# A change to a kernel

A Trainium2 kernel in raw Bass. Each change is traced through the code before it is run; then its result is given, and at the end why.

## The inputs

From the reference program:

~~~python
kernel_name = 'mk_xattn_ffn_d2_seqx_r4_22eaa5'
~~~

The reference program's inputs, by name, type and shape:

~~~text
x: float32 [4, 1024, 256]
ctx_1024: float32 [4, 77, 256]
mask_1x1xSxS2_fk1: float32 [1, 1, 1024, 77]
mask_Bx1xSxS2_bk1: bool [4, 1, 1024, 77]
L0_xattn_wq_w: float32 [256, 256]
L0_xattn_wq_b: float32 [256]
L0_xattn_wk_w: float32 [256, 256]
L0_xattn_wk_b: float32 [256]
L0_xattn_wv_w: float32 [256, 256]
L0_xattn_wv_b: float32 [256]
L0_xattn_wo_w: float32 [256, 256]
L0_xattn_wo_b: float32 [256]
L0_ffn_router: float32 [256, 8]
L0_ffn_experts_gate: float32 [8, 256, 128]
L0_ffn_experts_up: float32 [8, 256, 128]
L0_ffn_experts_down: float32 [8, 128, 256]
L0_ffn_shared_gate: float32 [256, 256]
L0_ffn_shared_up: float32 [256, 256]
L0_ffn_shared_down: float32 [256, 256]
L1_xattn_Wq: float32 [256, 256]
L1_xattn_bq: float32 [256]
L1_xattn_Wk: float32 [256, 256]
L1_xattn_bk: float32 [256]
L1_xattn_Wv: float32 [256, 256]
L1_xattn_bv: float32 [256]
L1_xattn_Wo: float32 [256, 256]
L1_xattn_bo: float32 [256]
L1_ffn_ln1_g: float32 [256]
L1_ffn_ln1_b: float32 [256]
L1_ffn_w1: float32 [1024, 256]
L1_ffn_b1: float32 [1024]
L1_ffn_ln2_g: float32 [1024]
L1_ffn_ln2_b: float32 [1024]
L1_ffn_w2: float32 [256, 1024]
L1_ffn_b2: float32 [256]
~~~

## The kernel

This version passes the check below. Parts that the changes do not touch are left out, as marked.

~~~python
from contextlib import ExitStack
import numpy as np
import concourse.bass as bass
from concourse import mybir
F32 = mybir.dt.float32
F32R = mybir.dt.float32r
BF16 = mybir.dt.bfloat16
U8 = mybir.dt.uint8
ALU = mybir.AluOpType
ACT = mybir.ActivationFunctionType
AX = mybir.AxisListType
P = 128
B, SQ, D = 4, 1024, 256
SK = 77
HEADS, DH = 16, 16
G = D // P
HG = HEADS // G
T = B * SQ // P
TB = SQ // P
CK = -(-HG * SK // P)
LASTK = HG * SK - (CK - 1) * P
QH = P // 4
PAIRS = HG // 2
NE, TOPK, DE, DS = 8, 2, 128, 256
CH = NE + DS // P
ST = 4
NG = T // ST
GW = ST * P
ROW = D + 2 * NE
TOKENS = T * P
REGION = TOKENS
NQ = TOPK * TOKENS // GW + NE - 1
WC = 2 * G * D + 2 * D
PIECE, RAW, SPLIT_FROM = 512, 4, 8
PIECES = CH + CH // 2
# ... lines 36 to 41 stand in the diff
HUGE = 3e38
MAGIC = 1.5 * 2.0 ** 23
# ... lines 44 to 49 left out
def count(eng, sem, n):
    if n > 0:
        eng.wait_ge(sem, n)
def lay_out_steps(step, lead, lag=0):
    for t in range(-lead, T + lag):
        step(t, t % 2, lambda k: 0 <= t + k < T)
def run_steps(eng, step, lead, lag=0):
    first, last = lag, T - lead
# ... lines 58 to 66 left out
def run_quads(eng, step):
    lead, lag = 2, 1
    some = lambda q: lambda k: 0 <= q + k < NQ
    for q in range(-lead, lag):
        step(q, q // 2, q % 2, some(q))
    pairs = (NQ - lead - lag) // 2
    with eng.Fori(0, pairs) as i:
        for u in range(2):
# ... lines 75 to 99 stand in the diff
    act.wait_ge(s_v, n + 1)
# ... lines 101 to 108 stand in the diff
    dve.tensor_tensor(v, v, rs, ALU.mult).then_inc(s_f, 1)
    dve.wait_ge(s_f, 5 * n + 2)
    dve.tensor_scalar(v, v, -0.5, 1.5, ALU.mult, ALU.add).then_inc(s_f, 1)
    dve.wait_ge(s_f, 5 * n + 3)
# ... lines 113 to 118 stand in the diff
    s = ctx.enter_context(nc.semaphore(name))
    sb["spent"].append(s.num)
# ... lines 121 to 129 left out
def mixed_rows(dram, a, first, n):
    at = 1 + a * TOKENS + first * P
    return dram["mixed"][at:at + n * P, :].rearrange("(t p) d -> p t d", p=P)
# ... lines 133 to 137 left out
def keys_phase(nc, dram, sb):
    with ExitStack() as ctx:
        sem = lambda n: taken(ctx, nc, sb, n + sb["tag"])
        sbt = lambda n, s, d=F32: ctx.enter_context(nc.sbuf_tensor(n + sb["tag"], s, d))
        s_c, s_masks = sem("const_step"), sem("masks")
        s_bn, s_var, s_y, s_f = (sem(n) for n in ("tile_stats", "variance", "inv_root", "factor_step"))
        st = sbt("tile_st", [P, TB, 6])
        vr, yr = sbt("var", [P, TB]), sbt("root", [P, TB])
        s_kt, s_kc, s_rep, s_v, s_vb, s_m, s_bvb, s_bo = (sem(n) for n in (
            "kT_ps", "kT_sb", "ctx_rep", "v_ps", "vbd", "mask_step", "bv_cols", "bo_ps"))
        rep = [sbt(f"rep{i}", [P, G, CK * P]) for i in range(2)]
        kt = sbt("kt", [P, G, B * SK])
        bvb = sbt("bvb", [P, G, P])
        pst = lambda n, s: ctx.enter_context(nc.psum_tensor(n + sb["tag"], s, F32))
# ... lines 152 to 158 left out
        first = slice(0, TB)
# ... lines 160 to 304 left out
def attention_phase(nc, dram, sb, layer):
    tag = sb["tag"]
    spent, sb["spent"] = sb["spent"] if layer else [], [] if layer else sb["spent"]
    with ExitStack() as ctx:
        sem = lambda n: taken(ctx, nc, sb, n + tag)
        sbt = lambda n, s, d=F32: ctx.enter_context(nc.sbuf_tensor(n + tag, s, d))
        pst = lambda n, s, d=F32: ctx.enter_context(nc.psum_tensor(n + tag, s, d))
        (early_st, early_mv, variances, roots, factor_step, padded, logged, refined, normed, xt_ps, xt_sb, q_ps, q_sb, scored, masked, maxed, shifted, exped, pt_ps, pt_sb,
# ... lines 313 to 318 stand in the diff
        J = -(-len(chunks) // 4)
        pair = lambda n, s: [sbt(f"{n}{i}", s) for i in range(2)]
        turned = sb["sx"][1][:].rearrange("p j d -> p (j d)")
        xn, xt = ([turned[:, (2 * n + i) * D:(2 * n + i + 1) * D] for i in range(2)] for n in range(2))
        q, ot, rc = (pair(n, [P, D]) for n in ("q", "ot", "rc"))
        rf = sbt("rf", [P, D])
        sm = pair("sm", [P, G, NS])
        mx = pair("mx", [P, G, HG])
        pr = pair("pr", [P, G, CK * P])
        if layer == 0:
# ... lines 329 to 335 stand in the diff
        pS = pst("pS", [P, 4, 512])
        pT = pst("pT", [P, 2, 512])
        joined = sem("joined")
        if layer == 1:
# ... lines 340 to 359 stand in the diff
        def ahead(t):
            if layer == 0:
                n, many = (TB + 2 * (t + 4), 2) if t < 0 else (2 * TB + t, 1)
# ... lines 363 to 369 stand in the diff
        def _(sp):
            if layer == 0:
                rows = lambda ap: ap.rearrange("(k p) n -> p k n", p=P)
                sp.dma_start(sb["rt"][:], rows(dram["rt"])).then_inc(sb["moe_in"], 16)
                sp.dma_start(sb["aw"][1][:], rows(dram["aw"][1])).then_inc(sb["att_in"][1], 16)
# ... lines 375 to 377 left out
                for n in range(max(ZEROINGS, PIECES)):
# ... lines 379 to 382 left out
                    if n < ZEROINGS:
                        sp.wait_ge(added, n + 1)
                        sp.dma_start(dram["slots"][n * blocks * GW:(n + 1) * blocks * GW, :]
                                     .rearrange("(n p j) d -> p n (j d)", p=P, j=ST),
                                     sb["sx"][0][:].rearrange("p (a j) d -> p a (j d)", a=1).broadcast_to([P, blocks, ST * ROW])
                                     ).then_inc(sb["zeroed"], 16)
                sp.wait_ge(sb["zeroed"], 16 * ZEROINGS)
# ... lines 390 to 396 stand in the diff
                    sp.dma_start(sb[name][:], dram[name].broadcast_to(list(sb[name].shape))).then_inc(sb["mlp_in"], 16)
        @block.gpsimd
        def _(pool):
# ... lines 400 to 408 left out
            def bias(t):
# ... lines 410 to 415 left out
            def step(t, u, has):
                if has(1):
                    shift(t + 1, 1 - u, 0)
                    shift(t + 1, 1 - u, 1)
                    bias(t + 1)
                if layer == 0 and 0 <= t - SPLIT_FROM < PIECES:
                    residue(t - SPLIT_FROM)
            def join(half):
                own = slice(half * ST, (half + 1) * ST)
                for a in range(TOPK):
                    if half == 0 and a == 0:
                        pool.wait_ge(y_in, 16 * TOPK)
                    if a > 0:
# ... lines 429 to 434 stand in the diff
                    if t in (-3, -2):
                        join(t + 3)
# ... lines 437 to 442 stand in the diff
            def turn_x(t, u):
                pe.wait_ge(normed, t + 1)
                count(pe, xt_sb, t)
                count(pe, q_sb, t)
                for k in range(G):
                    mm = pe.transpose(pA[:, k * P:(k + 1) * P], xn[u][:, k * P:(k + 1) * P], sb["ident"][:])
                mm.then_inc(xt_ps, 1)
# ... lines 450 to 505 left out
            def step(t, u, has):
                if has(0):
                    turn_p(t, u, 0)
                    turn_p(t, u, 1)
                if has(2):
                    queries(t + 2, u)
                if has(0):
                    turn_p(t, u, 2)
                if has(-1):
                    project(t - 1, 1 - u)
                if layer == 1 and t == TOTAL:
                    pe.wait_ge(q_sb, t + 3)
                    total()
                if has(3):
                    turn_x(t + 3, 1 - u)
                if has(2):
                    scores(t + 2, u)
                if has(0):
                    weigh(t, u)
            lay_out_steps(step, 4, 1)
        @block.scalar
# ... lines 527 to 533 stand in the diff
            def xt_out(t, u):
                act.wait_ge(xt_ps, t + 1)
                count(act, q_ps, t - 1)
                act.activation(xt[u], pA[:, 0:D], ACT.Copy).then_inc(xt_sb, 1)
            def exp(t, u, g):
                act.wait_ge(shifted, G * t + g + 1)
                if g == 0:
                    count(act, pt_ps, J * (t - 1))
                act.activation(pr[u][:, g, 0:NS], sm[u][:, g, :], ACT.Exp).then_inc(exped, 1)
            def pt_out(t, u, j):
# ... lines 544 to 549 stand in the diff
            def inverse(t, u):
# ... lines 551 to 553 left out
                act.activation(rc[u][:], rc[u][:], ACT.Exp, scale=-1.0).then_inc(recips, 1)
# ... lines 555 to 557 left out
            def step(t, u, has):
                if has(-1):
                    inverse(t - 1, 1 - u)
                if layer == 0 and 0 <= t - SPLIT_FROM < PIECES:
                    round_weights(t - SPLIT_FROM)
                if has(0):
                    pt_out(t, u, 0)
                    pt_out(t, u, 1)
                    pt_out(t, u, 2)
                if has(1):
                    exp(t + 1, 1 - u, 0)
                if has(3):
                    xt_out(t + 3, 1 - u)
                if has(1):
# ... lines 572 to 584 stand in the diff
                            act.activation(rounded[n], raw[n], ACT.Abs, accum_out=rowsum[:, n:n + 1]).then_inc(s_abs, 1)
# ... lines 586 to 591 left out
        def _(dve):
# ... lines 593 to 620 left out
            def add(t):
                dve.wait_ge(projected, t + 1)
                dve.wait_ge(biased, t + 1)
                dve.tensor_tensor(X[:, t, :], pO[:, 0:D], X[:, t, :], ALU.add).then_inc(added, 1)
            def stats(t, u):
                dve.wait_ge(added, t + 1)
# ... lines 627 to 633 stand in the diff
                for a in range(TOPK):
                    if a > 0:
                        dve.wait_ge(s_m, 1 + a)
                    of = X[:, ST:TB, :].rearrange("p t d -> p (t d)")
                    dve.tensor_tensor(of, of, sb["rep"][a][:, 0:ST * D], ALU.add).then_inc(s_m, 1)
# ... lines 639 to 657 left out
                dve.tensor_scalar(sb["wsi"][:], pA[:, 0:2], 1.0 / (HID * D), 1e-5, ALU.mult, ALU.max).then_inc(s_q, 1)
                dve.wait_ge(s_q, 1)
                dve.reciprocal(wsc[:], sb["wsi"][:]).then_inc(s_q, 1)
            def quantise(t):
                for n in range(2):
                    if t == SCALES[n]:
                        dve.wait_ge(s_q, 2)
                        dve.tensor_scalar(raw[n], raw[n], wsc[:, n:n + 1], 1.0, ALU.mult, ALU.min).then_inc(s_q, 1)
# ... lines 666 to 683 stand in the diff
                    refine(t - 1, 1 - u)
                    normalise(t - 1, 1 - u)
                if has(2):
                    q_out(t + 2, u)
                if has(1):
                    largest(t + 1, 1 - u, 1)
                if has(-1):
                    add(t - 1)
                if layer == 1 and t == TOTAL:
                    scales()
                if has(2):
                    mask(t + 2, u, 0)
                if has(-1):
                    stats(t - 1, 1 - u)
                if has(2):
                    mask(t + 2, u, 1)
                if has(-1):
# ... lines 701 to 706 stand in the diff
def moe_phase(nc, dram, sb):
    tag = sb["tag"]
    spent, sb["spent"] = sb["spent"], []
    with ExitStack() as ctx:
        sem = lambda n: taken(ctx, nc, sb, n + tag)
        sbt = lambda n, s, d=F32: ctx.enter_context(nc.sbuf_tensor(n + tag, s, d))
        pst = lambda n, s, d=F32: ctx.enter_context(nc.psum_tensor(n + tag, s, d))
# ... lines 714 to 718 left out
        (q_turned, q_high, q_low, q_meta, m_step, q_wg, q_wd, q_gated, q_silued, q_mixed, q_hh, q_hl, q_down, q_out,
         ys_free, rows_free) = (sem(n) for n in (
             "q_turned", "q_high", "q_low", "q_meta", "m_step", "q_wg", "q_wd", "q_gated", "q_silued", "q_mixed",
             "q_hh", "q_hl", "q_down", "q_out", "ys_free", "rows_free"))
# ... lines 723 to 729 stand in the diff
        flat_w = W[:].rearrange("p c w -> p (c w)")
        pair = lambda n, s, d=F32: [sbt(f"{n}{i}", s, d) for i in range(2)]
        vr, yr = sbt("var", [P, T]), sbt("root", [P, T])
# ... lines 733 to 750 left out
        owner, offset = sbt("owner", [P, NQ]), sbt("offset", [P, NQ])
# ... lines 752 to 758 left out
        rep = sb["rep"]
# ... lines 760 to 762 left out
        vf, yf, st = sbt("var_first", [P, ST]), sbt("root_first", [P, ST]), sbt("st", [P, ST, 6])
# ... lines 764 to 771 left out
        first = slice(0, ST)
        block = ctx.enter_context(nc.Block())
        X = sb["x"][:].rearrange("p t d -> p (t d)")
# ... lines 775 to 979 left out
            def step(q, h, u, has):
                if has(2):
                    quad_turn(q + 2, h + 1, u)
                if has(1):
                    quad_gate_up(q + 1, 1 - u)
                if has(0):
                    quad_down(q, u)
# ... lines 987 to 1078 left out
            def step(q, h, u, has):
                if has(0):
                    quad_hh(q, u)
                if has(2):
                    quad_high(q + 2, u, 0)
                    quad_high(q + 2, u, 1)
                    gate_up_weights(q + 2, u)
                if has(1):
                    down_weights(q + 1, 1 - u)
                    quad_silu(q + 1, 1 - u)
# ... lines 1089 to 1093 left out
        def _(dve):
# ... lines 1095 to 1298 left out
            def step(q, h, u, has):
                if has(-1):
                    quad_out(q - 1, 1 - u)
                if has(0):
                    quad_hl(q, u)
                if has(2):
                    quad_low(q + 2, u, 0)
                    quad_low(q + 2, u, 1)
                    meta(q + 2, h + 1, u)
                if has(1):
                    quad_product(q + 1, 1 - u)
# ... lines 1310 to 1316 left out
            for t in range(ST):
                last = dve.bn_stats(st[:, t, :], sb["x"][:, t, :])
            last.then_inc(s_bn, 1)
            dve.wait_ge(s_bn, 1)
            for t in range(ST):
                last = dve.bn_aggr(sb["mv"][:, t, :], st[:, t, :])
            last.then_inc(s_bn, 1)
            dve.wait_ge(s_bn, 2)
            variance(dve, sb, first, vf[:], s_var)
            factors(dve, sb, first, vf[:], yf[:], 0, s_y, s_f)
def mlp_phase(nc, dram, sb):
    with ExitStack() as ctx:
# ... lines 1329 to 1346 stand in the diff
        se = [sbt(f"se{i}", [P, 8]) for i in range(2)]
        sc = [sbt(f"sc{i}", [P, 8]) for i in range(2)]
        half = sbt("half", [P, 1])
# ... lines 1350 to 1363 stand in the diff
                sp.wait_ge(y_ok, t + 1)
                sp.dma_start(out[t * P:(t + 1) * P, :], tile(t)).then_inc(stored, 16)
# ... lines 1366 to 1507 stand in the diff
                dve.wait_ge(rooted, t + 1)
                dve.wait_ge(centred, t + 1)
                dve.scalar_tensor_tensor(hn[u][:], hn[u][:], col(se[u], 4), sb["c2"][:],
                                         ALU.mult, ALU.add).then_inc(affine, 1)
# ... lines 1512 to 1571 stand in the diff
        dram["slots"] = nc.dram_tensor("slots", (NE * REGION, ROW), F32).ap()
        dram["mixed"] = nc.dram_tensor("mixed", (1 + TOPK * TOKENS + 2 * GW, D), F32).ap()
        def keep(name, shape, dt=F32):
            sb[name] = ctx.enter_context(nc.sbuf_tensor(name, shape, dt))
# ... lines 1576 to 1590 left out
        keep("ctx", [P, G, B * SK])
        keep("m1", [P, T, SK], U8)
        keep("wsi", [P, 2])
        for name in ("m0_in", "moe_in", "mlp_in", "w_in", "zeros_ok", "zeroed", "split_high", "split_low", "stored"):
# ... lines 1595 to 1600 stand in the diff
        for name in ("aw", "bqkv", "bo"):
            sb[name] = [None, None]
        def attention_weights(stack, layer):
            for name, shape in (("aw", [P, G, 4 * D]), ("bqkv", [P, 3, G]), ("bo", [P, D])):
                sb[name][layer] = stack.enter_context(nc.sbuf_tensor(f"{name}{layer}", shape, F32))
# ... lines 1606 to 1620 left out
        sb["rep"] = [ctx.enter_context(nc.sbuf_tensor(f"rep{i}", [P, G * CK * P], F32)) for i in range(2)]
        sb["sx"] = [ctx.enter_context(nc.sbuf_tensor(f"sx{i}", [P, ST, ROW], F32)) for i in range(2)]
        sb["y_in"] = [ctx.enter_context(nc.semaphore(f"first_in{n}")) for n in range(2)]
# ... lines 1624 to 1627 left out
        with ExitStack() as first:
            attention_weights(first, 0)
            attention(0)
        sb["tag"] = "_f0"
        moe_phase(nc, dram, sb)
# ... lines 1633 to 1638 stand in the diff
        mlp_phase(nc, dram, sb)
def kernel(**inputs):
# ... lines 1641 to 1643 left out
    keep = {
# ... lines 1645 to 1665 left out
    arrays, dram = {}, {}
    for name, v in keep.items():
        arrays[name + "_in"] = np.ascontiguousarray(v)
        dram[name] = nc.dram_tensor(name + "_in", v.shape, mybir.dt.from_np(v.dtype), kind="ExternalInput").ap()
    dram["out"] = nc.dram_tensor("out_x", (B, SQ, D), F32, kind="ExternalOutput").ap()
    for name in ("aw", "bqkv", "bo"):
        dram[name] = [dram[name + "0"], dram[name + "1"]]
    build(nc, dram)
    return run_bass_kernel_spmd(nc, [arrays], core_ids=[0]).results[0]["out_x"]
~~~

## The check

Each version is built for the chip and then run in the instruction-level simulator with its race detector on. The run must end, and the outputs must be finite and agree with the reference within bounds. A version can fail by a data race, a semaphore race, a deadlock, NaN or inf, wrong values, a read of memory that it has not written, or a refusal by the build. The simulator fills memory that was never written with NaN and refuses most reads of bytes that still belong to an earlier tile.

## Change 1, to the kernel above

~~~diff
--- before.py
+++ after.py
@@ -36,6 +36,8 @@
 ZEROINGS = 16
 HID = 1024
 KH = HID // P
+QUAD = 4
+XT = T - TB
 MLP_ROWS = ("g1", "c1", "b1", "g2", "c2", "b2")
 EPS = 1e-5
 NEG = -1e9
@@ -75,25 +77,6 @@
             step(2 * i + (lag + u), i + u, (lag + u) % 2, lambda k: True)
     for q in range(lag + 2 * pairs, NQ + lag):
         step(q, q // 2, q % 2, some(q))
-NORM_STEPS = 8
-def norm_variance(dve, sb, r, s_r):
-    dve.tensor_scalar(r[:, 0, :], sb["mv"][:, :, 1], EPS, None, ALU.add).then_inc(s_r, 1)
-def norm_root(act, r, s_r, s_sd):
-    act.wait_ge(s_r, 1)
-    act.activation(r[:, 1, :], r[:, 0, :], ACT.Sqrt).then_inc(s_sd, 1)
-def norm_factors(dve, sb, r, s_r, s_sd):
-    v, s, y = r[:, 0, :], r[:, 1, :], r[:, 2, :]
-    dve.wait_ge(s_sd, 1)
-    steps = [lambda: dve.reciprocal(y, s),
-             lambda: dve.tensor_tensor(s, y, y, ALU.mult),
-             lambda: dve.tensor_tensor(s, s, v, ALU.mult),
-             lambda: dve.tensor_scalar(s, s, -0.5, 1.5, ALU.mult, ALU.add),
-             lambda: dve.tensor_tensor(sb["rs"][:], y, s, ALU.mult),
-             lambda: dve.tensor_tensor(v, sb["mv"][:, :, 0], sb["rs"][:], ALU.mult),
-             lambda: dve.tensor_scalar(sb["nm"][:], v, -1.0, None, ALU.mult)]
-    for n, step in enumerate(steps):
-        step().then_inc(s_r, 1)
-        dve.wait_ge(s_r, n + 2)
 def variance(dve, sb, tiles, v, s_v):
     dve.tensor_scalar(v, sb["mv"][:, tiles, 1], EPS, None, ALU.add).then_inc(s_v, 1)
 def inverse_root(act, v, y, n, s_v, s_y):
@@ -101,8 +84,8 @@
     act.activation(y, v, ACT.Ln).then_inc(s_y, 1)
     act.wait_ge(s_y, 2 * n + 1)
     act.activation(y, y, ACT.Exp, scale=-0.5).then_inc(s_y, 1)
-def factors(dve, sb, tiles, v, y, n, s_y, s_f):
-    rs, nm = sb["rs"][:, tiles], sb["nm"][:, tiles]
+def factors(dve, sb, tiles, v, y, n, s_y, s_f, to=("rs", "nm")):
+    rs, nm = sb[to[0]][:, tiles], sb[to[1]][:, tiles]
     dve.wait_ge(s_y, 2 * n + 2)
     dve.tensor_tensor(rs, y, y, ALU.mult).then_inc(s_f, 1)
     dve.wait_ge(s_f, 5 * n + 1)
@@ -113,6 +96,29 @@
     dve.tensor_tensor(rs, y, v, ALU.mult).then_inc(s_f, 1)
     dve.wait_ge(s_f, 5 * n + 4)
     dve.scalar_tensor_tensor(nm, sb["mv"][:, tiles, 0], -1.0, rs, ALU.mult, ALU.mult).then_inc(s_f, 1)
+def norm_x(act, sb, t, done):
+    act.activation(sb["ha"][:, t, :], sb["x"][:, t, :], ACT.Identity, scale=sb["rs_x"][:, t:t + 1],
+                   bias=sb["nm_x"][:, t:t + 1]).then_inc(done, 1)
+def affine_x(pool, sb, t, n, step, biased):
+    tile = sb["ha"][:, t, :]
+    pool.tensor_tensor(tile, tile, sb["g1"][:], ALU.mult).then_inc(step, 1)
+    pool.tensor_tensor(sb["x"][:, t, :], sb["x"][:, t, :], sb["b2"][:], ALU.add).then_inc(biased, 1)
+    pool.wait_ge(step, 2 * n + 1)
+    pool.tensor_tensor(tile, tile, sb["c1"][:], ALU.add).then_inc(step, 1)
+def largest_x(dve, sb, first, n, done):
+    dve.tensor_reduce(sb["sa"][:, 0, first:first + n], sb["ha"][:, first:first + n, :], AX.X, ALU.max,
+                      apply_absolute_value=True).then_inc(done, 1)
+def unit_x(dve, sb, of, done):
+    dve.tensor_scalar(sb["sa"][:, 1, of], sb["sa"][:, 0, of], sb["clip"][:, 0:1], 1.0 / 127.0, ALU.max,
+                      ALU.mult).then_inc(done, 1)
+def inverse_x(dve, sb, of, done):
+    dve.reciprocal(sb["sa"][:, 2, of], sb["sa"][:, 1, of]).then_inc(done, 1)
+def round_x(pool, sb, t, done):
+    tile = sb["ha"][:, t, :]
+    pool.tensor_scalar(tile, tile, sb["sa"][:, 2, t:t + 1], MAGIC, ALU.mult, ALU.add).then_inc(done, 1)
+def diagonal(pool, sb, t, done):
+    pool.tensor_scalar(sb["dg"][t % 2][:], sb["ident"][:], sb["sa"][:, 2, t:t + 1], 1.0, ALU.mult,
+                       ALU.mult).then_inc(done, 1)
 def first_pair(c):
     return min(max(c - 1, 0), PAIRS - 2)
 def taken(ctx, nc, sb, name):
@@ -313,6 +319,9 @@
          weighed, recips, o_norm, projected, biased, added, stated) = (sem(n) for n in (
              "early_st", "early_mv", "variances", "roots", "factor_step", "padded", "logged", "refined", "normed", "xt_ps", "xt_sb", "q_ps", "q_sb", "scored", "masked", "maxed", "shifted",
              "exped", "pt_ps", "pt_sb", "weighed", "recips", "o_norm", "projected", "biased", "added", "stated"))
+        if layer == 1:
+            (gathered, x_normed, x_step, x_biased, rows_ok, x_max, x_unit, x_inverse, x_round, x_diag) = (sem(n) for n in (
+                "gathered", "x_normed", "x_step", "x_biased", "rows_ok", "x_max", "x_unit", "x_inverse", "x_round", "x_diag"))
         NS = HG * SK
         HS = NS // 2
         chunks = [(g, c) for g in range(G) for c in range(CK)]
@@ -329,7 +338,7 @@
             spare = sb["V1"][:].rearrange("p b g c w -> p (b g c w)").rearrange("p (u n w) -> p u n w", u=2, w=P)
             pt = [spare[:, i, :, :] for i in range(2)]
         else:
-            pt = [buffer[:] for buffer in pair("pt", [P, G * CK, P])]
+            pt = [buffer[:].rearrange("p (n w) -> p n w", w=P) for buffer in sb["rep"]]
         st = pair("st", [P, 6])
         pA = pst("pA", [P, 512])
         pO = pst("pO", [P, 512])
@@ -340,20 +349,28 @@
             s_m, s_abs, s_tot, s_q, s_clip, y_in = (sem(n) for n in (
                 "first_step", "abs_sums", "abs_total", "quant_step", "clipped", "y_in"))
             rowsum, wsc = sbt("w_rowsum", [P, 2]), sbt("w_scale", [P, 2])
-            yb = [sbt(f"yb{a}", [P, TB, D]) for a in range(TOPK)]
+            yb = [sb["ha"][:, a * TB:(a + 1) * TB, :] for a in range(TOPK)]
             raw = [sb[n][:].rearrange("p k n -> p (k n)") for n in ("w1", "w2")]
             rounded = [sb[n][:].rearrange("p k n -> p (k n)") for n in ("q1", "q2")]
             ABS, TOTAL, SCALES, CLIPS, ROUNDS = (4, 5), 7, (11, 12), (13, 14), (16, 18)
+            ROWS = 8
         block = ctx.enter_context(nc.Block())
         aw, bqkv, bo = sb["aw"][layer], sb["bqkv"][layer], sb["bo"][layer]
         X, K, V, sel, MV = sb["x"], sb["K"], sb["V"], sb["sel"], sb["mv"]
         batch = lambda b: slice(b * TB, (b + 1) * TB)
+        own_norm, mlp_norm = ("rs", "nm"), ("rs_x", "nm_x")
         if layer == 0:
-            turns = [(batch(b), 0 if b == 1 else TB * (b - 1)) for b in range(1, B)]
+            turns = [(batch(b), 0 if b == 1 else TB * (b - 1), own_norm) for b in range(1, B)]
         else:
-            turns = [(slice(ST, TB), -3)] + [(batch(b), TB * b - 5) for b in range(1, B)]
-        turned_by = lambda t: sum(1 for of, _ in turns if of.start <= t)
+            turns = [(slice(ST, TB), -3, own_norm)] + [(batch(b), TB * b - 5, own_norm) for b in range(1, B)]
+            turns += [(batch(b), TB * (b + 1) + 1, mlp_norm) for b in range(B - 1)]
+            turns.sort(key=lambda turn: turn[1])
+        turned_by = lambda t, to: max([n + 1 for n, (of, _, what) in enumerate(turns) if what == to and of.start <= t],
+                                      default=0)
         FIRST = turns[0][0].start
+        def normed_at(t):
+            when = lambda n: n + TB + 3 if n < XT - 4 else T - 1 + (n - XT + 4) // 2
+            return [n for n in range(XT) if when(n) == t]
         vr = [sbt(f"var{b}", [P, TB]) for b in range(len(turns))]
         yr = [sbt(f"root{b}", [P, TB]) for b in range(len(turns))]
         early = sbt("early", [P, T, 6])
@@ -363,7 +380,8 @@
                 return [n + i for i in range(many) if n + i < T]
             if t == -4:
                 return list(range(ST, TB))
-            return [of.start + 2 * (t - turn + ST) + i for of, turn in turns[1:] if turn - ST <= t < turn for i in range(2)]
+            return [of.start + 2 * (t - turn + ST) + i for of, turn, what in turns[1:]
+                    if what == own_norm and turn - ST <= t < turn for i in range(2)]
         of_chunks = lambda j: range(4 * j, min(4 * j + 4, len(chunks)))
         rounds = [[(h + r, h) for h in range(PAIRS)] for r in range(2)]
         @block.sync
@@ -390,7 +408,7 @@
             else:
                 rows = lambda ap: ap.rearrange("(k p) n -> p k n", p=P)
                 for a in range(TOPK):
-                    sp.dma_start(yb[a][:], mixed_rows(dram, a, TB, TB)).then_inc(y_in, 16)
+                    sp.dma_start(yb[a], mixed_rows(dram, a, TB, TB)).then_inc(y_in, 16)
                 for name in ("w1", "w2"):
                     sp.dma_start(sb[name][:], rows(dram[name])).then_inc(sb["w_in"], 16)
                 for name in MLP_ROWS:
@@ -429,6 +447,29 @@
                         pool.wait_ge(joined, TOPK * half + a)
                     pool.tensor_tensor(X[:, TB:2 * TB, :][:, own, :], X[:, TB:2 * TB, :][:, own, :], yb[a][:, own, :],
                                        ALU.add).then_inc(joined, 1)
+            def rows_of(t):
+                if t == ROWS:
+                    pool.wait_ge(sb["mlp_in"], 16 * len(MLP_ROWS))
+                    pool.wait_ge(s_q, 2)
+                    pool.tensor_scalar(sb["clip"][:], sb["wsi"][:], 1e-5, None, ALU.mult).then_inc(rows_ok, 1)
+                for n, (name, at) in enumerate((("g1", ROWS), ("c1", ROWS), ("g2", ROWS + 1), ("c2", ROWS + 2))):
+                    if t == at:
+                        pool.tensor_scalar(sb[name][:], sb[name][:], sb["wsi"][:, n // 2:n // 2 + 1], None,
+                                           ALU.mult).then_inc(rows_ok, 1)
+            def for_mlp(t):
+                rows_of(t)
+                for n in normed_at(t - 1) + (normed_at(t) if t == T else []):
+                    if n == 0:
+                        pool.wait_ge(rows_ok, 3)
+                    pool.wait_ge(x_normed, n + 1)
+                    affine_x(pool, sb, n, n, x_step, x_biased)
+                if t >= T - 1:
+                    pool.wait_ge(x_inverse, 1)
+                    for n in (0, 1) if t == T - 1 else (2, 3):
+                        round_x(pool, sb, n, x_round)
+                    if t == T:
+                        for n in (0, 1):
+                            diagonal(pool, sb, n, x_diag)
             def with_results(t, u, has):
                 step(t, u, has)
                 if layer == 1:
@@ -437,6 +478,7 @@
                     for b, a, when in ((2, 0, 0), (3, 0, 1), (2, 1, 3), (3, 1, 5)):
                         if t == when:
                             fetch(pool, dram, sb, b, a)
+                    for_mlp(t)
             lay_out_steps(with_results, 3, 1)
         @block.tensor
         def _(pe):
@@ -527,7 +569,7 @@
         def _(act):
             act.preload_act_table_set("natural_log_exp_and_others")
             def norm(t, u):
-                count(act, factor_step, 5 * turned_by(t))
+                count(act, factor_step, 5 * turned_by(t, own_norm))
                 count(act, xt_ps, t - 1)
                 act.activation(xn[u], X[:, t, :], ACT.Identity, scale=sb["rs"][:, t:t + 1],
                                bias=sb["nm"][:, t:t + 1]).then_inc(normed, 1)
@@ -544,6 +586,8 @@
                 if j == 0:
                     count(act, weighed, t - 1)
                 act.wait_ge(pt_ps, J * t + j + 1)
+                if layer == 1 and t == 0 and j == 0:
+                    act.wait_ge(s_m, 4)
                 lo, n = 4 * j, len(of_chunks(j))
                 act.activation(pt[u][:, lo:lo + n, :].rearrange("p n t -> p (n t)"),
                                pT[:, (J * t + j) % 2, 0:n * P], ACT.Copy).then_inc(pt_sb, 1)
@@ -572,13 +616,18 @@
                     exp(t + 1, 1 - u, 1)
                 if has(4):
                     norm(t + 4, u)
-                for n, (of, turn) in enumerate(turns):
+                for n, (of, turn, _) in enumerate(turns):
                     if t == turn:
                         wide = of.stop - of.start
                         inverse_root(act, vr[n][:, 0:wide], yr[n][:, 0:wide], n, variances, roots)
             def with_weights(t, u, has):
                 step(t, u, has)
                 if layer == 1:
+                    for n in normed_at(t):
+                        if n == 0:
+                            act.wait_ge(joined, 2 * TOPK)
+                        act.wait_ge(factor_step, 5 * turned_by(n, mlp_norm))
+                        norm_x(act, sb, n, x_normed)
                     for n in range(2):
                         if t == ABS[n]:
                             act.wait_ge(sb["w_in"], 2 * 16)
@@ -627,7 +676,9 @@
                 dve.bn_stats(st[u][:], X[:, t, :]).then_inc(stated, 1)
             def gather(t, u):
                 dve.wait_ge(stated, t + 1)
-                dve.bn_aggr(MV[:, t, :], st[u][:])
+                last = dve.bn_aggr(MV[:, t, :], st[u][:])
+                if layer == 1:
+                    last.then_inc(gathered, 1)
             def first_results():
                 dve.tensor_scalar(sb["mask"][:], sb["m1"][:], 0.0, None, ALU.is_equal).then_inc(s_m, 1)
                 dve.wait_ge(sb["y_in"][1], 16 * TOPK)
@@ -666,18 +717,32 @@
                     if t == CLIPS[n]:
                         dve.wait_ge(s_q, 3 + n)
                         dve.tensor_scalar(raw[n], raw[n], -1.0, MAGIC, ALU.max, ALU.add).then_inc(s_clip, 1)
+            def first_units(t):
+                if t == T - 4:
+                    dve.wait_ge(x_step, 2 * QUAD)
+                    largest_x(dve, sb, 0, QUAD, x_max)
+                if t == T - 3:
+                    dve.wait_ge(rows_ok, 1)
+                    dve.wait_ge(x_max, 1)
+                    unit_x(dve, sb, slice(0, QUAD), x_unit)
+                if t == T - 2:
+                    dve.wait_ge(x_unit, 1)
+                    inverse_x(dve, sb, slice(0, QUAD), x_inverse)
             def step(t, u, has):
                 if layer == 1 and t == -4:
                     first_results()
                 if ahead(t):
                     early_stats(t)
-                for n, (of, turn) in enumerate(turns):
+                for n, (of, turn, to) in enumerate(turns):
                     wide = of.stop - of.start
                     if t == turn:
-                        dve.wait_ge(early_mv, of.stop - FIRST)
+                        if to == own_norm:
+                            dve.wait_ge(early_mv, of.stop - FIRST)
+                        else:
+                            dve.wait_ge(gathered, of.stop)
                         variance(dve, sb, of, vr[n][:, 0:wide], variances)
                     if t == turn + 1:
-                        factors(dve, sb, of, vr[n][:, 0:wide], yr[n][:, 0:wide], n, roots, factor_step)
+                        factors(dve, sb, of, vr[n][:, 0:wide], yr[n][:, 0:wide], n, roots, factor_step, to)
                 if has(1):
                     largest(t + 1, 1 - u, 0)
                 if has(-1):
@@ -701,6 +766,7 @@
                     gather(t - 1, 1 - u)
                 if layer == 1:
                     quantise(t)
+                    first_units(t)
                 if ahead(t):
                     early_moments(t)
             lay_out_steps(step, 4, 1)
@@ -723,7 +789,7 @@
         l_sb, lt_ps, s_bvb, s_bo, s_kt, s_kc, s_rep, s_v, s_vb, joined, s_bn, s_var, s_y, s_f = (sem(n) for n in (
             "l_sb", "lt_ps", "bv_cols", "bo_ps", "kT_ps", "kT_sb", "ctx_rep", "v_ps", "vbd", "joined", "tile_stats",
             "variance_first", "inv_root_first", "factor_first"))
-        moved = [[sem(f"moved{u}_{j}") for j in range(ST)] for u in range(2)]
+        moved = sb["moved"]
         loaded = [sem(f"loaded{u}") for u in range(2)]
         out_moved = sb["out_moved"]
         W = sb["W"]
@@ -1329,18 +1395,17 @@
         sem = lambda n: ctx.enter_context(nc.semaphore(n + "_m"))
         sbt = lambda n, s, d=F32: ctx.enter_context(nc.sbuf_tensor(n + "_m", s, d))
         pst = lambda n, s, d=F32: ctx.enter_context(nc.psum_tensor(n + "_m", s, d))
-        (x_step, biased, xmax_ok, xs1_ok, xs_ok, diag_ok, qx_ok, qat_ps, qat_sb, up_ps, gelu_ok, mean_ok,
-         squared, var_ok, rooted, centred, affine, hmax_ok, hs1_ok, hs_ok, qh_ok, qct_ps, qct_sb,
+        (variances, roots, factor_step, x_normed, x_step, biased, x_max, x_unit, x_inverse, diag_ok, qx_ok, qat_ps, qat_sb,
+         up_ps, gelu_ok, mean_ok, squared, var_ok, rooted, centred, affine, hmax_ok, hs1_ok, hs_ok, qh_ok, qct_ps, qct_sb,
          down_ps, y_ok, half_ok) = (sem(n) for n in (
-             "x_step", "biased", "xmax_ok", "xs1_ok", "xs_ok", "diag_ok", "qx_ok", "qat_ps", "qat_sb", "up_ps",
-             "gelu_ok", "mean_ok", "squared", "var_ok", "rooted", "centred", "affine", "hmax_ok", "hs1_ok",
-             "hs_ok", "qh_ok", "qct_ps", "qct_sb", "down_ps", "y_ok", "half_ok"))
+             "variances", "roots", "factor_step", "x_normed", "x_step", "biased", "x_max", "x_unit", "x_inverse", "diag_ok",
+             "qx_ok", "qat_ps", "qat_sb", "up_ps", "gelu_ok", "mean_ok", "squared", "var_ok", "rooted", "centred", "affine",
+             "hmax_ok", "hs1_ok", "hs_ok", "qh_ok", "qct_ps", "qct_sb", "down_ps", "y_ok", "half_ok"))
         stored = sb["stored"]
-        r, s_r, s_sd = sbt("r", [P, 3, T]), sem("rstd_step"), sem("sd")
-        ha = [sbt(f"ha{i}", [P, D]) for i in range(2)]
-        sa = [sbt(f"sa{i}", [P, 8]) for i in range(2)]
-        dg = [sbt(f"dg{i}", [P, P]) for i in range(2)]
-        qat = [sbt(f"qat{i}", [P, G, P], BF16) for i in range(2)]
+        ha, sa, dg = sb["ha"], sb["sa"], sb["dg"]
+        last = slice(XT, T)
+        vr, yr = sbt("var", [P, T - XT]), sbt("root", [P, T - XT])
+        qat = [sbt(f"qat{i}", [P, 2, G, P], BF16) for i in range(2)]
         ge = [sbt(f"ge{i}", [P, HID]) for i in range(2)]
         hn = [sbt(f"hn{i}", [P, HID]) for i in range(2)]
         sq = sbt("sq", [P, HID])
@@ -1350,14 +1415,17 @@
         qct = [sbt(f"qct{i}", [P, KH, P], BF16) for i in range(2)]
         pU = [pst(f"pU{i}", [P, HID]) for i in range(2)]
         pC = pst("pC", [P, HID])
-        pA = pst("pA", [P, 512])
+        pA = pst("pA", [P, 2, D])
         pY = pst("pY", [P, 512])
         block = ctx.enter_context(nc.Block())
-        X = sb["x"][:].rearrange("p t d -> p (t d)")
         out = dram["out"].rearrange("b s d -> (b s) d")
-        LEAD, LAG = 6, 1
-        tile = lambda t: X[:, t * D:(t + 1) * D]
+        LEAD = 6
+        tile = lambda t: sb["x"][:, t, :]
         col = lambda s, n: s[:, n:n + 1]
+        READY = 2
+        def run(step):
+            for t in range(-LEAD, T):
+                step(t, t % 2, lambda k: 0 <= t + k < T)
         @block.sync
         def _(sp):
             for t in range(T):
@@ -1366,142 +1434,133 @@
             sp.wait_ge(stored, 16 * T)
         @block.gpsimd
         def _(pool):
-            pool.wait_ge(sb["mlp_in"], 16 * len(MLP_ROWS))
             pool.memset(half[:], -0.5).then_inc(half_ok, 1)
             pool.wait_ge(half_ok, 1)
-            pool.wait_ge(s_r, NORM_STEPS)
-            def x_affine(t, u):
-                if t >= 2:
-                    pool.wait_ge(qat_ps, t - 1)
-                pool.tensor_scalar(ha[u][:], tile(t), sb["rs"][:, t:t + 1], sb["nm"][:, t:t + 1],
-                                   ALU.mult, ALU.add).then_inc(x_step, 1)
-                pool.wait_ge(x_step, 3 * t + 1)
-                pool.tensor_tensor(ha[u][:], ha[u][:], sb["g1"][:], ALU.mult).then_inc(x_step, 1)
-                pool.tensor_tensor(tile(t), tile(t), sb["b2"][:], ALU.add).then_inc(biased, 1)
-                pool.wait_ge(x_step, 3 * t + 2)
-                pool.tensor_tensor(ha[u][:], ha[u][:], sb["c1"][:], ALU.add).then_inc(x_step, 1)
-            def diagonal(t, u):
-                pool.wait_ge(xs_ok, 3 * t + 3)
-                if t >= 2:
-                    pool.wait_ge(up_ps, t - 1)
-                pool.tensor_scalar(dg[u][:], sb["ident"][:], col(sa[u], 4), 1.0, ALU.mult, ALU.mult).then_inc(diag_ok, 1)
+            def rounded(t):
+                pool.wait_ge(x_inverse, t // QUAD)
+                round_x(pool, sb, t, qx_ok)
+            def turned_scale(t):
+                pool.wait_ge(x_inverse, t // QUAD)
+                pool.wait_ge(up_ps, t - 1)
+                diagonal(pool, sb, t, diag_ok)
             def root(t, u):
                 pool.wait_ge(var_ok, t + 1)
                 pool.tensor_tensor(col(se[u], 4), col(se[u], 3), half[:], ALU.pow).then_inc(rooted, 1)
             def step(t, u, has):
-                if has(6):
-                    x_affine(t + 6, u)
-                if has(5):
-                    diagonal(t + 5, 1 - u)
+                if has(2):
+                    pool.wait_ge(affine, t + 3)
+                if has(7) and t + 7 >= QUAD:
+                    rounded(t + 7)
+                if has(6) and t + 6 >= READY:
+                    turned_scale(t + 6)
                 if has(3):
                     root(t + 3, 1 - u)
-            lay_out_steps(step, LEAD, LAG)
+                if 0 <= t + 4 < T - XT:
+                    pool.wait_ge(x_normed, t + 5)
+                    affine_x(pool, sb, XT + t + 4, t + 4, x_step, biased)
+            run(step)
         @block.tensor
         def _(pe):
-            def turn_x(t, u):
-                pe.wait_ge(qx_ok, t + 1)
-                if t >= 1:
-                    pe.wait_ge(qat_sb, t)
-                for k in range(G):
-                    mm = pe.transpose(pA[:, k * P:(k + 1) * P], ha[u][:, k * P:(k + 1) * P], sb["ident"][:])
+            def turn_x(p):
+                count(pe, qx_ok, 2 * p + 2 - QUAD)
+                count(pe, qat_sb, p)
+                for n in range(2):
+                    for k in range(G):
+                        mm = pe.transpose(pA[:, n, k * P:(k + 1) * P], ha[:, 2 * p + n, k * P:(k + 1) * P], sb["ident"][:])
                 mm.then_inc(qat_ps, 1)
             def offset(t, u):
-                pe.wait_ge(diag_ok, t + 1)
-                if t >= 2:
-                    pe.wait_ge(gelu_ok, t - 1)
+                count(pe, diag_ok, t + 1 - READY)
+                count(pe, gelu_ok, t - 1)
                 for n in range(2):
                     half_row = slice(n * 512, (n + 1) * 512)
                     pe.matmul(pU[u][:, half_row], dg[u][:], sb["b1"][:, half_row], start=True, stop=False)
             def up(t, u):
-                pe.wait_ge(qat_sb, t + 1)
+                pe.wait_ge(qat_sb, t // 2 + 1)
                 for n in range(2):
                     half_row = slice(n * 512, (n + 1) * 512)
                     for k in range(G):
-                        mm = pe.matmul(pU[u][:, half_row], qat[u][:, k, :], sb["q1"][:, k, half_row],
+                        mm = pe.matmul(pU[u][:, half_row], qat[t // 2 % 2][:, t % 2, k, :], sb["q1"][:, k, half_row],
                                        start=False, stop=(k == G - 1))
                 mm.then_inc(up_ps, 1)
             def turn_h(t, u):
                 pe.wait_ge(qh_ok, t + 1)
-                if t >= 1:
-                    pe.wait_ge(qct_sb, t)
+                count(pe, qct_sb, t)
                 for k in range(KH):
                     mm = pe.transpose(pC[:, k * P:(k + 1) * P], hn[u][:, k * P:(k + 1) * P], sb["ident"][:])
                 mm.then_inc(qct_ps, 1)
             def down(t, u):
                 pe.wait_ge(qct_sb, t + 1)
-                if t >= 1:
-                    pe.wait_ge(y_ok, t)
+                count(pe, y_ok, t)
                 for k in range(KH):
                     mm = pe.matmul(pY[:, 0:D], qct[u][:, k, :], sb["q2"][:, k, :], start=(k == 0), stop=(k == KH - 1))
                 mm.then_inc(down_ps, 1)
             def step(t, u, has):
-                if has(4):
-                    turn_x(t + 4, u)
-                    offset(t + 4, u)
                 if has(1):
                     turn_h(t + 1, 1 - u)
                 if has(4):
                     up(t + 4, u)
+                if has(5):
+                    if (t + 5) % 2 == 0:
+                        turn_x((t + 5) // 2)
+                    offset(t + 5, 1 - u)
                 if has(1):
                     down(t + 1, 1 - u)
-            lay_out_steps(step, LEAD, LAG)
+            run(step)
         @block.scalar
         def _(act):
-            norm_root(act, r, s_r, s_sd)
-            def x_turned(t, u):
-                act.wait_ge(qat_ps, t + 1)
-                if t >= 2:
-                    act.wait_ge(up_ps, t - 1)
-                act.activation(qat[u][:].rearrange("p k n -> p (k n)"), pA[:, 0:D], ACT.Copy,
-                               bias=-MAGIC).then_inc(qat_sb, 1)
+            inverse_root(act, vr[:], yr[:], 0, variances, roots)
+            def x_turned(p):
+                act.wait_ge(qat_ps, p + 1)
+                count(act, up_ps, 2 * (p - 1))
+                act.activation(qat[p % 2][:].rearrange("p n k q -> p (n k q)"), pA[:].rearrange("p n d -> p (n d)"),
+                               ACT.Copy, bias=-MAGIC).then_inc(qat_sb, 1)
             def h_rounded(t, u):
-                act.wait_ge(hs_ok, 2 * t + 1)
+                act.wait_ge(hs_ok, t + 1)
                 act.activation(hn[u][:], hn[u][:], ACT.Copy, bias=MAGIC, scale=col(sc[u], 2)).then_inc(qh_ok, 1)
             def squares(t, u):
                 act.wait_ge(mean_ok, t + 1)
-                if t >= 1:
-                    act.wait_ge(squared, t)
+                count(act, squared, t)
                 act.activation(sq[:], ge[u][:], ACT.Square, bias=col(se[u], 1),
                                accum_out=col(se[u], 2)).then_inc(squared, 1)
             def h_turned(t, u):
                 act.wait_ge(qct_ps, t + 1)
-                if t >= 2:
-                    act.wait_ge(down_ps, t - 1)
+                count(act, down_ps, t - 1)
                 act.activation(qct[u][:].rearrange("p k n -> p (k n)"), pC[:], ACT.Copy, bias=-MAGIC).then_inc(qct_sb, 1)
             def gelu(t, u):
                 act.wait_ge(up_ps, t + 1)
-                if t >= 2:
-                    act.wait_ge(squared, t - 1)
-                    act.wait_ge(centred, t - 1)
-                act.activation(ge[u][:], pU[u][:], ACT.Gelu, scale=col(sa[u], 3),
+                count(act, squared, t - 1)
+                count(act, centred, t - 1)
+                act.activation(ge[u][:], pU[u][:], ACT.Gelu, scale=sa[:, 1, t:t + 1],
                                accum_out=col(se[u], 0)).then_inc(gelu_ok, 1)
             def step(t, u, has):
-                if has(4):
-                    x_turned(t + 4, u)
-                if has(1):
-                    h_rounded(t + 1, 1 - u)
                 if has(3):
                     squares(t + 3, 1 - u)
                 if has(1):
                     h_turned(t + 1, 1 - u)
                 if has(4):
                     gelu(t + 4, u)
-            lay_out_steps(step, LEAD, LAG)
+                if has(5) and (t + 5) % 2 == 0:
+                    x_turned((t + 5) // 2)
+                if 0 <= t + 4 < T - XT:
+                    if t == -4:
+                        act.wait_ge(factor_step, 5)
+                    norm_x(act, sb, XT + t + 4, x_normed)
+                if has(2):
+                    h_rounded(t + 2, u)
+            run(step)
         @block.vector
         def _(dve):
-            norm_variance(dve, sb, r, s_r)
-            norm_factors(dve, sb, r, s_r, s_sd)
-            dve.wait_ge(sb["mlp_in"], 16 * len(MLP_ROWS))
+            variance_of = variance
+            variance_of(dve, sb, last, vr[:], variances)
             def mean(t, u):
                 dve.wait_ge(gelu_ok, t + 1)
                 dve.tensor_scalar(col(se[u], 1), col(se[u], 0), -1.0 / HID, None, ALU.mult).then_inc(mean_ok, 1)
             def centre(t, u):
                 dve.wait_ge(mean_ok, t + 1)
-                if t >= 2:
-                    dve.wait_ge(qct_ps, t - 1)
+                count(dve, qct_ps, t - 1)
                 dve.scalar_tensor_tensor(hn[u][:], ge[u][:], col(se[u], 1), sb["g2"][:],
                                          ALU.add, ALU.mult).then_inc(centred, 1)
-            def variance(t, u):
+            def variance_h(t, u):
                 dve.wait_ge(squared, t + 1)
                 dve.tensor_scalar(col(se[u], 3), col(se[u], 2), 1.0 / HID, EPS, ALU.mult, ALU.add).then_inc(var_ok, 1)
             def scale(t, u):
@@ -1512,60 +1571,50 @@
             def largest_h(t, u):
                 dve.wait_ge(affine, t + 1)
                 dve.tensor_reduce(col(sc[u], 0), hn[u][:], AX.X, ALU.max, apply_absolute_value=True).then_inc(hmax_ok, 1)
-            def largest_x(t, u):
-                dve.wait_ge(x_step, 3 * t + 3)
-                dve.tensor_reduce(col(sa[u], 0), ha[u][:], AX.X, ALU.max, apply_absolute_value=True).then_inc(xmax_ok, 1)
             def unit_h(t, u):
                 dve.wait_ge(hmax_ok, t + 1)
-                dve.tensor_scalar(col(sc[u], 1), col(sc[u], 0), 1e-5, 1.0 / 127.0, ALU.max, ALU.mult).then_inc(hs1_ok, 1)
-            def unit_x(t, u):
-                dve.wait_ge(xmax_ok, t + 1)
-                dve.tensor_scalar(col(sa[u], 1), col(sa[u], 0), 1e-5, 1.0 / 127.0, ALU.max, ALU.mult).then_inc(xs1_ok, 1)
-            def factors_h(t, u):
+                dve.tensor_scalar(col(sc[u], 1), col(sc[u], 0), sb["clip"][:, 1:2], 1.0 / 127.0, ALU.max,
+                                  ALU.mult).then_inc(hs1_ok, 1)
+            def inverse_h(t, u):
                 dve.wait_ge(hs1_ok, t + 1)
                 dve.reciprocal(col(sc[u], 2), col(sc[u], 1)).then_inc(hs_ok, 1)
-                dve.tensor_scalar(col(sc[u], 3), col(sc[u], 1), sb["wsi"][:, 1:2], None, ALU.mult).then_inc(hs_ok, 1)
-            def factors_x(t, u):
-                dve.wait_ge(xs1_ok, t + 1)
-                dve.reciprocal(col(sa[u], 2), col(sa[u], 1)).then_inc(xs_ok, 1)
-                dve.tensor_scalar(col(sa[u], 3), col(sa[u], 1), sb["wsi"][:, 0:1], None, ALU.mult).then_inc(xs_ok, 1)
-            def round_x(t, u):
-                dve.wait_ge(xs_ok, 3 * t + 1)
-                dve.tensor_scalar(ha[u][:], ha[u][:], col(sa[u], 2), MAGIC, ALU.mult, ALU.add).then_inc(qx_ok, 1)
-            def inverse_x(t, u):
-                dve.wait_ge(xs_ok, 3 * t + 2)
-                dve.reciprocal(col(sa[u], 4), col(sa[u], 3)).then_inc(xs_ok, 1)
             def result(t, u):
                 dve.wait_ge(down_ps, t + 1)
-                dve.wait_ge(biased, t + 1)
-                dve.wait_ge(hs_ok, 2 * t + 2)
-                dve.scalar_tensor_tensor(tile(t), pY[:, 0:D], col(sc[u], 3), tile(t), ALU.mult, ALU.add).then_inc(y_ok, 1)
+                if t >= XT:
+                    dve.wait_ge(biased, t - XT + 1)
+                dve.scalar_tensor_tensor(tile(t), pY[:, 0:D], col(sc[u], 1), tile(t), ALU.mult, ALU.add).then_inc(y_ok, 1)
+            def units(t):
+                q, phase = (t + 10) // QUAD, (t + 10) % QUAD
+                if not 1 <= q < T // QUAD:
+                    return
+                if phase < 2:
+                    first = q * QUAD + 2 * phase
+                    count(dve, x_step, 2 * (first + 2 - XT))
+                    largest_x(dve, sb, first, 2, x_max)
+                elif phase == 2:
+                    dve.wait_ge(x_max, 2 * q)
+                    unit_x(dve, sb, slice(q * QUAD, (q + 1) * QUAD), x_unit)
+                else:
+                    dve.wait_ge(x_unit, q)
+                    inverse_x(dve, sb, slice(q * QUAD, (q + 1) * QUAD), x_inverse)
             def step(t, u, has):
                 if has(3):
                     mean(t + 3, 1 - u)
+                if has(0):
+                    result(t, u)
                 if has(2):
                     scale(t + 2, u)
-                if has(0):
-                    result(t, u)
-                if has(5):
-                    largest_x(t + 5, 1 - u)
-                if has(2):
                     largest_h(t + 2, u)
-                if has(5):
-                    unit_x(t + 5, 1 - u)
+                units(t)
                 if has(2):
                     unit_h(t + 2, u)
-                if has(5):
-                    factors_x(t + 5, 1 - u)
-                if has(2):
-                    factors_h(t + 2, u)
-                if has(5):
-                    inverse_x(t + 5, 1 - u)
-                    round_x(t + 5, 1 - u)
+                    inverse_h(t + 2, u)
+                if t == -5:
+                    factors(dve, sb, last, vr[:], yr[:], 0, roots, factor_step, ("rs_x", "nm_x"))
                 if has(3):
                     centre(t + 3, 1 - u)
-                    variance(t + 3, 1 - u)
-            lay_out_steps(step, LEAD, LAG)
+                    variance_h(t + 3, 1 - u)
+            run(step)
 def build(nc, dram):
     with ExitStack() as ctx:
         sb = {"spent": []}
@@ -1595,6 +1644,7 @@
             sb[name] = ctx.enter_context(nc.semaphore(name))
         sb["x_in"] = [ctx.enter_context(nc.semaphore(f"x_in{b}")) for b in range(B)]
         sb["raw_in"] = [ctx.enter_context(nc.semaphore(f"raw_in{n}")) for n in range(RAW)]
+        sb["moved"] = [[ctx.enter_context(nc.semaphore(f"moved{u}_{j}")) for j in range(ST)] for u in range(2)]
         sb["out_moved"] = [ctx.enter_context(nc.semaphore(f"out_moved{n}")) for n in range(2)]
         sb["got"] = [[ctx.enter_context(nc.semaphore(f"got{a}_{b}")) for b in range(B)] for a in range(TOPK)]
         sb["att_in"] = [ctx.enter_context(nc.semaphore(f"att_in{n}")) for n in range(2)]
@@ -1633,6 +1683,12 @@
         moe.close()
         for name, w in zip(MLP_ROWS, (D, D, HID, HID, HID, D)):
             keep(name, [P, w])
+        keep("ha", [P, T, D])
+        keep("sa", [P, 3, T])
+        keep("clip", [P, 2])
+        keep("rs_x", [P, T])
+        keep("nm_x", [P, T])
+        sb["dg"] = [ctx.enter_context(nc.sbuf_tensor(f"dg{n}", [P, P], F32)) for n in range(2)]
         keep("q1", [P, G, HID], BF16)
         keep("q2", [P, KH, D], BF16)
         attention(1)
~~~

### Trace

1. Hunks in order.
- Constants: QUAD=4, XT=24 (T=32, TB=8).
- `norm_*` helpers removed, with `s_r`, `s_sd`.
- `factors` takes target names; new helpers write `ha`, `sa`, `dg`, `x`.
- Ten new layer-1 semaphores.
- Layer-1 `pt` aliases `sb["rep"]`; `yb` aliases `ha` tiles 0..15.
- `turns` gains three `mlp_norm` turns; `normed_at` added; `ahead` filtered.
- Pool: `rows_of`, `for_mlp`. Act: `s_m` wait, `norm_x`. DVE: `gathered`, `first_units`.
- `moved` made global.
- `mlp_phase` rescheduled; `pA` is [P,2,D], `qat` is [P,2,G,P].
- New kept tensors.

2. `turns`, layer 1. Own turns at -3, 3, 11, 19; mlp turns at 9, 17, 25. Sorted: own, own, mlp0, own, mlp1, own, mlp2, n=0..6. `turned_by(0, mlp_norm)`=3 gives `factor_step`>=15; tile 23 gives 35. At step 9 DVE waits `gathered`>=8, and `gather(7)` was issued at step 8. Does the `variance` overwrite anything live? It writes only `vr[n]`. `norm(8)` at step 4 needs 10, posted by `factors` at step 4; the own-turn times are unchanged. Counts agree.

3. `normed_at`. Tiles 0..19 fall at steps 11..30, tiles 20,21 at 31, tiles 22,23 at 32=T. Pool takes `normed_at(t-1)` and at T both 20,21 and 22,23. All 24 tiles pass in order, `x_step` ends at 48. In `affine_x`, `pool.wait_ge(step, 2 * n + 1)` is met only by tile n's multiply, since the earlier 2n increments precede it.

4. `ha` over `yb`. Does `norm_x` overwrite rows that `join` still reads? `act.wait_ge(joined, 2 * TOPK)` at n==0 covers all four joins. `affine_x` adds `b2` to `x` after `x_normed`>=n+1, which follows `gathered`, `stated` and `added` through `factor_step`. Ordered.

5. `pt` over `rep`. `rep` is G·CK·P = 1280 columns, ten chunks of 128. `first_results` reads `sb["rep"][a]`; it posts `s_m` once for the mask and twice for the adds, 3 in the printed lines. The new wait is `act.wait_ge(s_m, 4)`. The passing waits `1 + a` agree with the count of 3 up to there; whether a fourth increment follows lies in lines 639 to 657, which are left out. With one, `pt[0]` and the later `pt[1]` writes follow both reads.

6. `rows_of`. Step 8 waits `mlp_in` and `s_q`>=2, posted by `scales()` at step 7. Issue order is clip, g1, c1, g2, c2, with `rows_ok` 1..5. The first wait on Pool, `rows_ok`>=3, comes at step 12 (n=0), when all five are issued. Can other increments meet it? The Trainium skill, GPSIMD Engine Reference, says an instruction completes only when all eight cores are done and each core takes instructions in turn, working on its own 16 partitions; the third increment therefore belongs to c1. All operands are SBUF, legal on Pool. `clip`, `g2`, `c2` are next read by DVE after `rows_ok`>=1 or after the block ends.

7. `first_units`. Step 28 waits `x_step`>=8, tile 3 done at Pool step 15. Steps 29 and 30 chain `x_max`, `x_unit`, `x_inverse`. Pool rounds tiles 0,1 at 31 and 2,3 at 32, then writes `dg[0]`, `dg[1]`. `round_x` follows `largest_x` through that chain. No cycle: each wait names an earlier step.

8. MLP input counts. `units` has q=1 at steps -6..-3, q=7 at 18..21. `x_max` gains 2 per quad, matching `2 * q`. Pool `rounded(t+7)` runs tiles 4..31 at steps -3..24; tile 4 needs `x_inverse`>=1 from DVE step -3. `qx_ok` for pair p=2 is 2 (tiles 4,5), for p=15 it is 28. `turned_scale` covers tiles 2..31, and `offset(2)` waits `diag_ok`>=1. For q=6 (step 14) `x_step`>=4 covers tiles 24,25, done at Pool steps -4,-3; the last is `2*(32-24)`=16. `biased` 1..8 matches `t - XT + 1`.

9. Deadlock search. Pool step -4 waits `up_ps`>=1; PE issues `up(0)` at step -4 after `qat_sb`>=1 from Act step -5. Pool then waits `x_normed`>=1; Act step -4 waits `factor_step`>=5 from DVE step -5, which needs only `roots`>=2. In a middle step t=10, Pool waits `affine`>=13; DVE `scale(12)` needs `rooted`>=13 from Pool step 9. `root(13)` needs `variance_h(13)`, which needs `squares(13)`, first in Act step 10. PE `turn_h(11)` needs `h_rounded(11)` from Act step 9; `offset(15)` needs `diag_ok`>=14 from Pool step 9, which waited `up_ps`>=14 from PE step 9 before `offset(14)`, itself fed by Pool step 8. Nothing closes on itself.

10. PSUM. `pA` is 512 fp32, one bank; the total is 4+2+1+1=8 banks, unchanged. `turn_x(p)` waits `qat_sb`>=p before rewriting it. `x_turned(p)` waits `up_ps`>=2(p-1), the last reader of `qat[p%2]`. `offset(t+5)` now opens `pU[1-u]` a step early. The Trainium skill, PSUM — Partial Sum Buffer, says a first matmul clears written-bits only in its own bank; between `offset` and `up` only `pY`, `pC`, `pA` are written. `count(pe, gelu_ok, t - 1)` frees the banks.

11. Small columns `se`, `sc`. `gelu(t+4)` writes `se[u]` col 0, last read by `mean(t+2)`: `centred`>=t+3 follows `mean_ok`. `mean(t+3)` rewrites col 1: `gelu_ok` follows `squared` and `centred` of tile t+1. `root(t+3)` rewrites col 4 after `affine`>=t+3, which covers `scale(t+1)`. `unit_h(t+2)` rewrites `sc[u]` col 1, read by `result(t)` earlier in the same DVE step. `unit_h` waits `hmax_ok`, posted by `largest_h`, issued after `result` on the same queue. `result(t)` reads col 1 after `down_ps`, which chains back through `qh_ok`, `hs_ok`, `hs1_ok`. `inverse_h(t+2)` follows `h_rounded(t)` by the same `down_ps` wait.

12. Values. g1 and c1 are scaled by w=`wsi[0]`, so ha'=w·ha; clip is 1e-5·w; `sa[1]`=w·unit, the old `sa` col 3; `sa[2]` is its reciprocal, the old col 4, and ha'·sa[2]=ha/unit. g2, c2 and `wsi[1]` give the same identity for `sc` col 1. Only rounding differs. `inverse_root` with one Newton step replaces Sqrt, as in the attention phases.

13. Space and names. Layer-1 attention gains `ha` 32768 B, loses `yb` 16384 B and `pt` 10240 B, plus about 1.7 KiB and three `vr`/`yr` pairs; the total cannot be formed. `last` in `mlp_phase` stays a slice, and `variance_of` binds the module function since the local one is renamed. Semaphores grow by about 14; `moved` leaves the `spent` list, whose use is left out.

14. Weighing. No printed line yields a certain fault. The riskiest new access is `pt` over `rep`, closed by `act.wait_ge(s_m, 4)`, whose fourth increment is unprinted; next is `unit_h` against `result`, closed by `dve.wait_ge(hmax_ok, t + 1)`. A race or a space refusal remains possible, but the version is expected to pass.

Verdict before the run: it passes the check (chance of passing: 62 in 100).

### Result

The version passed the check. It also gave the right result on a Trainium2 chip.

## Why change 1 passed

A near version deadlocked:

~~~text
DeadlockException: Deadlock detected!
simulate(): machine quiescent with 16 timeline(s) still parked — deadlock:
  core 0 I-12016: parked on SemWait { wait: SyncWait { sync_type: semaphore, id: 97, ant_name: Some("barrier_Pool_Activation_PE_DVE_SP_release"), wait_mode: sem_ge_imm, wait_value: Some(1), wait_reg: None }, receive_overhead_ns: 4 }
  core 0 I-12018: parked on SemWait { wait: SyncWait { sync_type: semaphore, id: 97, ant_name: Some("barrier_Pool_Activation_PE_DVE_SP_release"), wait_mode: sem_ge_imm, wait_value: Some(1), wait_reg: None }, receive_overhead_ns: 12 }
[cut]
~~~

From that version to this one:

~~~diff
--- before.py
+++ after.py
@@ -370,6 +370,6 @@
         FIRST = turns[0][0].start
         def normed_at(t):
-            first = lambda n: min(n % TB + TB * (n // TB + 1) + 3, T - 1 + n % 2 if n >= XT - 4 else T)
-            return [n for n in range(XT) if first(n) == t]
+            when = lambda n: n + TB + 3 if n < XT - 4 else T - 1 + (n - XT + 4) // 2
+            return [n for n in range(XT) if when(n) == t]
         vr = [sbt(f"var{b}", [P, TB]) for b in range(len(turns))]
         yr = [sbt(f"root{b}", [P, TB]) for b in range(len(turns))]
@@ -790,5 +790,5 @@
             "l_sb", "lt_ps", "bv_cols", "bo_ps", "kT_ps", "kT_sb", "ctx_rep", "v_ps", "vbd", "joined", "tile_stats",
             "variance_first", "inv_root_first", "factor_first"))
-        moved = [[sem(f"moved{u}_{j}") for j in range(ST)] for u in range(2)]
+        moved = sb["moved"]
         loaded = [sem(f"loaded{u}") for u in range(2)]
         out_moved = sb["out_moved"]
@@ -1645,4 +1645,5 @@
         sb["x_in"] = [ctx.enter_context(nc.semaphore(f"x_in{b}")) for b in range(B)]
         sb["raw_in"] = [ctx.enter_context(nc.semaphore(f"raw_in{n}")) for n in range(RAW)]
+        sb["moved"] = [[ctx.enter_context(nc.semaphore(f"moved{u}_{j}")) for j in range(ST)] for u in range(2)]
         sb["out_moved"] = [ctx.enter_context(nc.semaphore(f"out_moved{n}")) for n in range(2)]
         sb["got"] = [[ctx.enter_context(nc.semaphore(f"got{a}_{b}")) for b in range(B)] for a in range(TOPK)]
~~~

The delicate place is the layer-1 hand-over from `norm_x` on Act to `affine_x` on Pool. The rule comes from the code: the waits on `x_normed` and `x_step` are computed from the tile number n, so tiles must be issued in rising order. Only Pool increments `x_step`, twice per tile, and `pool.wait_ge(step, 2 * n + 1)` passes only if n tiles came before.

The line that keeps this is `when = lambda n: n + TB + 3 if n < XT - 4 else T - 1 + (n - XT + 4) // 2`. It puts tiles 20 and 21 at step 31 and tiles 22 and 23 at step 32, so Pool's last step runs 20, 21, 22, 23.

The near version used `T - 1 + n % 2`, giving 20 and 22 at step 31 and 21 and 23 at step 32. Pool then ran 20, 22. `x_step` stood at 42 after tile 20 and at 43 after the multiply of tile 22, while the wait asked for 45. The missing increments lay behind that wait. The two versions also differ in where `moved` is allocated; those lines do not touch `x_step`, and the uses of `moved` are left out.

The printed message names only I-12016 and I-12018, parked on `barrier_Pool_Activation_PE_DVE_SP_release`; these are likely engines waiting for Pool at the end of the block. The chip run was of the passing version; the near version on a chip is not run.

The trace in hindsight. The forecast was right. Step 3 decided it: it placed tiles 20, 21 at step 31 and 22, 23 at step 32 and tied that order to `2 * n + 1`. Step 14 ranked other places as riskier.

Step 13 is false in "Semaphores grow by about 14": the attention phase adds 10 and `mlp_phase` goes from 28 to 30, so the growth is 12. Step 10 is wrong to list `pA` among the tensors written between `offset` and `up` of one tile: `turn_x` comes before `offset` in the step, so only `pY` and `pC` are written there; its conclusion stands.

Step 5 rested on left-out lines; the run ended, so `s_m` does reach 4. Step 13 could not form the space total; the build accepted the kernel. The race detector raised nothing on `unit_h` against `result` in step 11.

To carry over. When a change adds a function that assigns tiles to steps and the semaphore waits are computed from the tile number, list the issue order by hand, above all where the last tiles are packed into the final steps. Check that each wait value is reached by increments issued before it.
